# Reordering of key projections, value products and PSUM copies in the attention loop, and of the down products, widening copies and clock-keeping matmuls at the end of the FFN

A Trainium2 kernel in raw Bass, reviewed for correctness before it was run.

## The reference

~~~python
import numpy as np
import jax
import jax.numpy as jnp
def _softmax(x, axis=-1):
    return jax.nn.softmax(x, axis=axis)
def _gelu(x):
    return jax.nn.gelu(x, approximate=True)
def _silu(x):
    return jax.nn.silu(x)
def _sigmoid(x):
    return jax.nn.sigmoid(x)
def _layernorm(x, axis=-1, eps=1e-05):
    m = jnp.mean(x, axis=axis, keepdims=True)
    v = jnp.var(x, axis=axis, keepdims=True)
    return (x - m) / jnp.sqrt(v + eps)
def _scatter_add(tgt, idx, src, axis=0):
    return tgt.at[idx].add(src)
def _segment_sum(src, seg, n):
    return jax.ops.segment_sum(src, seg, n)
kernel_name = 'mk_adaln_attn_ffn_d1_seqx_r4_95f5b3'
def setup_inputs(seed: int=0):
    np.random.seed(seed)
    _w = jnp.asarray
    def _rec_inputs():
        import jax
        import jax.numpy as jnp
        _rk = jax.random.key(seed)
        x = -0.000125 + 0.9999 * jax.random.normal(jax.random.fold_in(_rk, 1), (64, 64, 256), jnp.float32)
        _lenS = 64 - jax.random.randint(jax.random.fold_in(_rk, 7), (64,), 0, max(1, 64 // 4) + 1, jnp.int32)
        _lenS2 = 64 - jax.random.randint(jax.random.fold_in(_rk, 8), (64,), 0, max(1, 64 // 4) + 1, jnp.int32)
        condB_deltat = jax.random.uniform(jax.random.fold_in(_rk, 11), (64,), jnp.float32, 0.0, 1.99976)
        itok_B_0_2 = jax.random.randint(jax.random.fold_in(_rk, 12), (64,), 0, 3, jnp.int32)
        return (x, condB_deltat, itok_B_0_2)
    x, condB_deltat, itok_B_0_2 = _rec_inputs()
    def _L0_cond_setup():
        import jax, jax.numpy as jnp
        import numpy as np
        B, F, T = (64, 64, 256)
        key = jax.random.key(seed)
        k1, k2, k3, k4 = jax.random.split(key, 4)
        x = jax.random.normal(k1, (B, 2 * F, T), dtype=jnp.float32)
        delta_t = jax.random.uniform(k2, (B,), dtype=jnp.float32, minval=0.5, maxval=2.0)
        amplitudes = jax.random.uniform(k3, (F,), dtype=jnp.float32, minval=0.7, maxval=1.3)
        frequencies = jax.random.uniform(k4, (F,), dtype=jnp.float32, minval=0.0, maxval=2.0 * np.pi)
        return {'x': x, 'delta_t': delta_t, 'amplitudes': amplitudes, 'frequencies': frequencies}
    _L0_cond_all = _L0_cond_setup()
    _L0_cond_in = {k: v for k, v in _L0_cond_all.items() if k in ('amplitudes', 'frequencies')}
    del _L0_cond_all
    def _L0_attn_setup():
        import jax, jax.numpy as jnp
        import numpy as np
        LN_EPS = 1e-05
        def _layernorm(x):
            mu = jnp.mean(x, axis=-1, keepdims=True)
            var = jnp.var(x, axis=-1, keepdims=True)
            return (x - mu) * jax.lax.rsqrt(var + LN_EPS)
        key = jax.random.key(seed)
        k1, k2, k3 = jax.random.split(key, 3)
        B, L, D = (2, 1024, 256)
        x = jax.random.normal(k1, (B, L, D), dtype=jnp.float32)
        W_qkv = jax.random.normal(k2, (3 * D, D), dtype=jnp.float32) * 0.02
        W_o = jax.random.normal(k3, (D, D), dtype=jnp.float32) * 0.02
        log_gamma = jnp.zeros((16,), dtype=jnp.float32)
        return {'x': x, 'W_qkv': W_qkv, 'W_o': W_o, 'log_gamma': log_gamma}
    _L0_attn_all = _L0_attn_setup()
    _L0_attn_in = {k: v for k, v in _L0_attn_all.items() if k in ('W_qkv', 'W_o', 'log_gamma')}
    del _L0_attn_all
    def _L0_cond2_setup():
        import jax, jax.numpy as jnp
        import numpy as np
        NEG_INF = -1e+30
        key = jax.random.key(seed)
        k1, k2, k3, k4, k5 = jax.random.split(key, 5)
        B, S, D, A = (16, 256, 256, 64)
        hidden = jax.random.normal(k1, (B, S, D), dtype=jnp.float32)
        W1 = jax.random.normal(k2, (D, A), dtype=jnp.float32) / np.sqrt(D)
        b1 = jax.random.normal(k3, (A,), dtype=jnp.float32) * 0.01
        v = jax.random.normal(k4, (A,), dtype=jnp.float32) / np.sqrt(A)
        prompt_type_ids = jax.random.randint(k5, (B,), 0, 3, dtype=jnp.int32)
        return {'hidden': hidden, 'W1': W1, 'b1': b1, 'v': v, 'prompt_type_ids': prompt_type_ids}
    _L0_cond2_all = _L0_cond2_setup()
    _L0_cond2_in = {k: v for k, v in _L0_cond2_all.items() if k in ('W1', 'b1', 'v')}
    del _L0_cond2_all
    def _L0_ffn_setup():
        import jax, jax.numpy as jnp
        import numpy as np
        QMAX = 127.0
        def _ste_round(v):
            return v + jax.lax.stop_gradient(jnp.round(v) - v)
        def _act_fake_quant(x, clip_factor):
            scale = jax.nn.sigmoid(clip_factor) * jnp.max(jnp.abs(x)) / QMAX
            return jnp.clip(_ste_round(x / scale), -QMAX - 1.0, QMAX) * scale
        def _weight_fake_quant(w):
            scale = jnp.max(jnp.abs(w), axis=1, keepdims=True) / QMAX
            return jnp.clip(_ste_round(w / scale), -QMAX - 1.0, QMAX) * scale
        key = jax.random.key(seed)
        k1, k2, k3, k4 = jax.random.split(key, 4)
        B, S, H, I = (8, 2048, 256, 704)
        return {'x': jax.random.normal(k1, (B, S, H), dtype=jnp.float32), 'clip_x': jnp.full((1,), 4.0, dtype=jnp.float32), 'clip_down': jnp.full((1,), 4.0, dtype=jnp.float32), 'w_gate': jax.random.normal(k2, (I, H), dtype=jnp.float32) * 0.02, 'w_up': jax.random.normal(k3, (I, H), dtype=jnp.float32) * 0.02, 'w_down': jax.random.normal(k4, (H, I), dtype=jnp.float32) * 0.02}
    _L0_ffn_all = _L0_ffn_setup()
    _L0_ffn_in = {k: v for k, v in _L0_ffn_all.items() if k in ('clip_x', 'clip_down', 'w_gate', 'w_up', 'w_down')}
    del _L0_ffn_all
    return {'x': x, 'condB_deltat': condB_deltat, 'itok_B_0_2': itok_B_0_2, 'L0_cond_amplitudes': _L0_cond_in['amplitudes'], 'L0_cond_frequencies': _L0_cond_in['frequencies'], 'L0_attn_W_qkv': _L0_attn_in['W_qkv'], 'L0_attn_W_o': _L0_attn_in['W_o'], 'L0_attn_log_gamma': _L0_attn_in['log_gamma'], 'L0_cond2_W1': _L0_cond2_in['W1'], 'L0_cond2_b1': _L0_cond2_in['b1'], 'L0_cond2_v': _L0_cond2_in['v'], 'L0_ffn_clip_x': _L0_ffn_in['clip_x'], 'L0_ffn_clip_down': _L0_ffn_in['clip_down'], 'L0_ffn_w_gate': _L0_ffn_in['w_gate'], 'L0_ffn_w_up': _L0_ffn_in['w_up'], 'L0_ffn_w_down': _L0_ffn_in['w_down']}
def reference(x, condB_deltat, itok_B_0_2, L0_cond_amplitudes, L0_cond_frequencies, L0_attn_W_qkv, L0_attn_W_o, L0_attn_log_gamma, L0_cond2_W1, L0_cond2_b1, L0_cond2_v, L0_ffn_clip_x, L0_ffn_clip_down, L0_ffn_w_gate, L0_ffn_w_up, L0_ffn_w_down):
    import jax
    import jax.numpy as jnp
    def _L0_cond_ref(x, delta_t, amplitudes, frequencies):
        import jax, jax.numpy as jnp
        import numpy as np
        B, F, T = (64, 64, 256)
        Bn = x.shape[0]
        Fn = amplitudes.shape[0]
        a = amplitudes[None, :] ** delta_t[:, None]
        ang = frequencies[None, :] * delta_t[:, None]
        c = a * jnp.cos(ang)
        s = a * jnp.sin(ang)
        xr = x.reshape(Bn, Fn, 2, -1)
        x0, x1 = (xr[:, :, 0], xr[:, :, 1])
        out0 = c[..., None] * x0 - s[..., None] * x1
        out1 = s[..., None] * x0 + c[..., None] * x1
        return jnp.stack([out0, out1], axis=2).reshape(x.shape)
    def _L0_attn_ref(x, W_qkv, W_o, log_gamma):
        import jax, jax.numpy as jnp
        import numpy as np
        LN_EPS = 1e-05
        def _layernorm(x):
            mu = jnp.mean(x, axis=-1, keepdims=True)
            var = jnp.var(x, axis=-1, keepdims=True)
            return (x - mu) * jax.lax.rsqrt(var + LN_EPS)
        B, L, D = x.shape
        H = log_gamma.shape[0]
        dk = D // H
        qkv = (x @ W_qkv.T).reshape(B, L, 3, H, dk)
        q, k, v = (qkv[:, :, 0], qkv[:, :, 1], qkv[:, :, 2])
        k = _layernorm(k)
        gamma = jax.nn.sigmoid(log_gamma).reshape(1, H, 1, 1)
        qT = jnp.transpose(q, (1, 0, 2, 3))
        kT = jnp.transpose(k, (1, 0, 2, 3))
        vT = jnp.transpose(v, (1, 0, 2, 3))
        def step(S, qkv_t):
            q_t, k_t, v_t = qkv_t
            S = gamma * S + v_t[..., :, None] * k_t[..., None, :]
            y_t = jnp.einsum('bhde,bhe->bhd', S, q_t)
            return (S, y_t)
        S0 = jnp.zeros((B, H, dk, dk), dtype=x.dtype)
        _, ys = jax.lax.scan(step, S0, (qT, kT, vT))
        y = jnp.transpose(ys, (1, 0, 2, 3)).reshape(B, L, D)
        return y @ W_o.T
    def _L0_cond2_ref(hidden, W1, b1, v, prompt_type_ids):
        import jax, jax.numpy as jnp
        import numpy as np
        NEG_INF = -1e+30
        B, S, D = hidden.shape
        attn_in = jnp.tanh(jnp.einsum('bsd,da->bsa', hidden, W1) + b1)
        scores = jnp.einsum('bsa,a->bs', attn_in, v)
        idx = jnp.arange(S)
        j = idx[:, None]
        l = idx[None, :]
        prefix_m = l <= j
        postfix_m = l >= j
        cloze_m = l != j
        pt = prompt_type_ids[:, None, None]
        mask = jnp.where(pt == 0, prefix_m[None], jnp.where(pt == 1, postfix_m[None], cloze_m[None]))
        masked_scores = jnp.where(mask, scores[:, None, :], NEG_INF)
        p = jax.nn.softmax(masked_scores, axis=-1)
        cnt = jnp.sum(mask, axis=-1).astype(hidden.dtype)
        pooled = jnp.einsum('bjl,bld->bjd', p, hidden) / cnt[..., None]
        return pooled
    def _L0_ffn_ref(x, clip_x, clip_down, w_gate, w_up, w_down):
        import jax, jax.numpy as jnp
        import numpy as np
        QMAX = 127.0
        def _ste_round(v):
            return v + jax.lax.stop_gradient(jnp.round(v) - v)
        def _act_fake_quant(x, clip_factor):
            scale = jax.nn.sigmoid(clip_factor) * jnp.max(jnp.abs(x)) / QMAX
            return jnp.clip(_ste_round(x / scale), -QMAX - 1.0, QMAX) * scale
        def _weight_fake_quant(w):
            scale = jnp.max(jnp.abs(w), axis=1, keepdims=True) / QMAX
            return jnp.clip(_ste_round(w / scale), -QMAX - 1.0, QMAX) * scale
        xq = _act_fake_quant(x, clip_x[0])
        gate = jnp.einsum('bsh,ih->bsi', xq, _weight_fake_quant(w_gate))
        up = jnp.einsum('bsh,ih->bsi', xq, _weight_fake_quant(w_up))
        h = _act_fake_quant(jax.nn.silu(gate) * up, clip_down[0])
        return jnp.einsum('bsi,hi->bsh', h, _weight_fake_quant(w_down))
    x = x + _L0_attn_ref(_L0_cond_ref(x, condB_deltat, L0_cond_amplitudes, L0_cond_frequencies), L0_attn_W_qkv, L0_attn_W_o, L0_attn_log_gamma)
    x = x + _L0_ffn_ref(_L0_cond2_ref(x, L0_cond2_W1, L0_cond2_b1, L0_cond2_v, itok_B_0_2), L0_ffn_clip_x, L0_ffn_clip_down, L0_ffn_w_gate, L0_ffn_w_up, L0_ffn_w_down)
    return x
_drawn_inputs = setup_inputs
def setup_inputs(seed=0):
    import zlib
    import numpy as np
    out = dict(_drawn_inputs(seed))
    spreads = {'L0_attn_log_gamma': (0.0, 0.8)}
    factors = {'L0_cond2_W1': 8.0,
     'L0_cond2_b1': 8.0,
     'L0_cond2_v': 8.0,
     'L0_ffn_w_gate': 8.0,
     'L0_ffn_w_up': 8.0,
     'L0_ffn_w_down': 8.0}
    for name, (base, spread) in spreads.items():
        noise = np.random.default_rng([zlib.crc32(name.encode()), seed]).standard_normal(out[name].shape)
        drawn = base * np.exp(spread * noise) if base else spread * noise
        out[name] = jnp.asarray(drawn.astype(out[name].dtype))
    for name, factor in factors.items():
        out[name] = (out[name] * factor).astype(out[name].dtype)
    return out
~~~

## The kernel before

This version passed the check below.

Parts that the change does not touch are left out, as marked.

~~~python
from contextlib import ExitStack
import numpy as np
import concourse.bass as bass
from concourse import mybir
ALU = mybir.AluOpType
ACT = mybir.ActivationFunctionType
AX = mybir.AxisListType
F32 = mybir.dt.float32
F32R = mybir.dt.float32r
BF16 = mybir.dt.bfloat16
I32 = mybir.dt.int32
I8 = mybir.dt.int8
P = 128
B, S, D = 64, 64, 256
NH, DK = 16, 16
NA = 64
NI = 704
TOK = B * S
DC = D // P
HC = NH // DC
QR = HC // 2
HW = D // 2
PP = 4
TG = PP * P
G = TOK // TG
NPAIR = TOK // P
IC = -(-NI // P)
LAST = IC - 1
IH = NI - LAST * P
TB = 1024
NB = TOK // TB
U = 2 * LAST + 1
V = LAST + 1
LENT = ((3, 5), (1, 3, 5), (1, 3, 5), (1, 3))
POOL_WIDENS = (1, 3, 5)
QMAX = 127.0
LN_EPS = 1e-5
NEG = 1e30
TWO_PI = 2.0 * np.pi
# ... lines 40 to 42 left out
ROUND = 1.5 * 2.0**23
RSQRT_SEED = float(0x5F3759DF)
NEWTON = 3
def build(nc, x, x_t, row, kinds, cols, w_qkv_t, w_o_t, w_o, w1, w_gate, w_up, w_down, out):
# ... lines 47 to 49 left out
    cs_dram = nc.dram_tensor("cs_dram", [2, TOK], F32).ap()
    x1_dram = nc.dram_tensor("x1_dram", [D, TOK], F32).ap()
    x1_u = x1_dram.rearrange("(c p) (n t) -> n p c t", p=P, t=512)
    with ExitStack() as ctx:
        def sb(name, shape, dt=F32):
            return ctx.enter_context(nc.sbuf_tensor(name, shape, dt))
        def sem(name):
            return ctx.enter_context(nc.semaphore(name))
        psum = ctx.enter_context(nc.psum_tensor("psum", [P, 8 * 512], F32))
# ... lines 59 to 92 left out
        at_raw = [0]
        def raw(rows, cols, dt=F32):
            n = rows * cols * (1 if dt == I8 else 4) // 4
            at_raw[0] += n
# ... lines 97 to 210 left out
        SMALL = 16 * 2
        S_BANK = [4, 5, 6, 7]
        NS = DC * QR
        Y_BANK = [[bank[4], bank[5]], [bank[6], bank[7]]]
        K_BANK, Q_BANK, V_BANK = bank[0:2], bank[2:4], bank[0:2]
# ... lines 216 to 280 left out
        def _(sp):
# ... lines 282 to 294 left out
            for i, w in ((1, w_up), (0, w_gate)):
                sp.dma_start(raw_gu[i][:, 0:LAST, :], w[0:LAST * P, :].rearrange("(i p) d -> p i d", p=P)).then_inc(ld_gu[i], 16)
                for b in range(2):
                    sp.dma_start(raw_gu[i][IH * b:IH * b + IH, LAST, :], w[LAST * P:NI, :]).then_inc(ld_gu[i], 16)
            sp.dma_start(raw_d, w_down.rearrange("(c p) i -> p c i", p=P)).then_inc(ld_d, 16)
            def rows(g):
                sp.wait_ge(rot_done, g)
                sp.dma_start(xinT, xt_g[g]).then_inc(xin_in, 16)
# ... lines 303 to 331 left out
            for u in range(2 * NB - 2):
                sp.wait_ge(fin_ok, DC * u + DC)
                sp.dma_start(out_u[u], pooledT[:, :, 512 * u:512 * u + 512]).then_inc(out_ok, 16)
            def last_out(u, c):
                sp.dma_start(out_u[u][:, c:c + 1, :], pooledT[:, c:c + 1, 512 * u:512 * u + 512]).then_inc(out_ok, 16)
            sp.wait_ge(fin_ok, 4 * (NB - 1) + 1)
            last_out(2 * NB - 2, 1)
            sp.wait_ge(fin_ok, 4 * (NB - 1) + 2)
            last_out(2 * NB - 1, 0)
            sp.wait_ge(fin_pool, 1)
            last_out(2 * NB - 2, 0)
            sp.wait_ge(fin_ok, 4 * (NB - 1) + 3)
            last_out(2 * NB - 1, 1)
            sp.wait_ge(out_ok, 16 * (2 * NB - 2 + 2 * DC))
        @block.gpsimd
        def _(pool):
# ... lines 348 to 446 left out
            for n in range(NB):
                for v in range(V):
                    if pool_widens(n, v):
                        m = span(v) // 512
                        wait_squeezed(pool, n, v)
                        pool.tensor_copy(hid_q[:, U * n + 2 * v:U * n + 2 * v + m, 0:512], h8[:, 2 * v:2 * v + m, :]).then_inc(hq_pool, 1)
            pool.wait_ge(scaled, 1)
            pool.wait_ge(x1_in_ok[2 * NB - 2], 16)
# ... lines 455 to 457 left out
        def _(act):
# ... lines 459 to 475 left out
            def gate_weights_last():
                act.wait_ge(gu_tr, 2)
                act.activation(gT[0][:, 1, :], gu_bank(0, 1)[:, 0:NI], ACT.Copy).then_inc(gate_w_ok, 1)
            def down_weights(part):
                act.wait_ge(d_tr, 1)
                if part == 0:
                    act.activation(dT[:, 0:4, :], bank[0][:, :].bitcast(BF16), ACT.Copy).then_inc(dT_ok, 1)
                    return
                last_rows = bank[1][:, :].bitcast(BF16)
                act.activation(dT[:, 4, :], last_rows[:, 0:D], ACT.Copy).then_inc(dT_ok, 1)
                for b in range(2):
                    half = slice(IH * b, IH * b + IH)
                    act.activation(dT[half, LAST, :], last_rows[half, D:2 * D], ACT.Copy).then_inc(dT_ok, 1)
            def k_copies(g, k):
                act.wait_ge(k_mm, DC * g + k + 1)
                act.activation(ksq[:, k, :], K_BANK[k][:, :], ACT.Square).then_inc(ksq_ok, 1)
# ... lines 492 to 545 left out
            act.activation(wT[:, 2, :, :], raw_qkv[:, :, 2 * D:3 * D], ACT.Copy).then_inc(w_ok, 1)
            act.wait_ge(ld_o, 16)
            act.activation(woT[:, :, :], raw_o, ACT.Copy).then_inc(w_ok, 1)
            k_copies(0, 0)
            k_copies(0, 1)
            act.wait_ge(cs_tr, 1)
            act.activation(cs_T[:, :], bank[4][0:2 * NPAIR, 0:P], ACT.Copy).then_inc(csT_ok, 1)
            act.wait_ge(dec_arg, 1)
            act.activation(decay, decay, ACT.Exp).then_inc(dec_exp, 1)
            q_copies(0, 0)
            q_copies(0, 1)
            for g in range(G):
                c = g - 1
                if g + 1 < G and g:
                    next_x(g + 1)
                if g:
                    x1_columns(c, 0)
                    x1_columns(c, 1)
                if g >= 2 and g < G:
                    weights_t(c - 1)
                if g:
                    hidden_tanh(c)
                if g >= 2:
                    pooled_rows(c - 1)
                if g:
                    exponents(c)
                if g == 0:
                    next_x(1)
                if g + 1 < G:
                    k_copies(g + 1, 0)
                y_copy(g, 0)
                if g + 1 < G:
                    k_copies(g + 1, 1)
                    q_copies(g + 1, 0)
                y_copy(g, 1)
                if g == G - 1:
                    weights_t(c)
                if g + 1 < G:
                    q_copies(g + 1, 1)
                if g == 0:
                    act.wait_ge(g_sc_ok[1], 1)
                    integers(raw_gu[1], gu_8[1], gu_ints[1], g_inv[:, 1, :], gu_int)
                if g == 1:
                    act.activation(clip_s[:, 0, :], clip, ACT.Exp, scale=-1.0).then_inc(lg_exp, 1)
                    act.wait_ge(d_sc_ok, 1)
                    integers(raw_d, d_8, d_ints[:, :, :], d_amax[:, 1, :], d_int)
                if g == 2:
                    act.wait_ge(g_sc_ok[0], 1)
                    integers(raw_gu[0], gu_8[0], gu_ints[0], g_inv[:, 0, :], gu_int)
            down_weights(1)
            hidden_tanh(G - 1)
            down_weights(0)
            exponents(G - 1)
            weights_t(G - 1)
            pooled_rows(G - 2)
            act.activation(table[:, :], f_col[:, :], ACT.Silu)
            gate_weights_last()
            pooled_rows(G - 1)
            def round_rows(i, k):
                if i == 2:
                    act.wait_ge(xq0_ok, DC)
                elif i > 2:
                    act.wait_ge(xq_ok, i - 2)
# ... lines 609 to 631 left out
            for n in range(NB):
                for v in range(V):
                    if dve_squeezes(n, v) or n == 0 and v == 0:
                        continue
                    if n:
                        wait_widened(act, n - 1, v)
                    act.activation(h8_flat[:, 1024 * v:1024 * v + span(v)], hid_step(n, v), ACT.Identity,
                                   scale=k_col[:, v:v + 1]).then_inc(h8_act, 1)
            act.wait_ge(dc_ok, 1)
            act.wait_ge(d_mm, 4 * (NB - 1) + 1)
            act.activation(silu_3[:, 0:512], bank[4 * ((NB - 1) % 2)][:, :], ACT.Identity, scale=d_col[:, 0:1]).then_inc(scaled, 1)
        @block.tensor
        def _(pe):
            pe.wait_ge(consts, 1)
            def parts(o, n, hi, lo, w_hi, w_lo, low_ready, signal, stationary_w):
                def mm(w, x, k, start=False, stop=False):
                    return pe.matmul(o, w(k), x(k), start=start, stop=stop) if stationary_w else pe.matmul(o, x(k), w(k), start=start, stop=stop)
                for k in range(n):
                    mm(w_hi, hi, k, start=(k == 0))
                    mm(w_lo, hi, k)
                low_ready()
                for k in range(n):
                    last = mm(w_hi, lo, k, stop=(k == n - 1))
                if signal is not None:
                    last.then_inc(signal, 1)
            def scores(g, c):
# ... lines 658 to 663 left out
                for p in range(PP):
                    for b in range(2):
                        t = p * P + b * S
                        for r in range(QR):
                            if c == 1 and p == 0 and b == 0:
                                pe.wait_ge(dec_done, NS * g + r + 1)
                            rows = slice(32 * r, 32 * r + 32)
                            mm = pe.matmul(bank[S_BANK[r]][S * b:S * b + S, p * P:p * P + P], kT[rows, c, t:t + S], qblk[rows, c, :, t:t + S],
                                           start=True, stop=True)
                            if p == PP - 1 and b == 1:
                                mm.then_inc(s_mm, 1)
            def values(g, half, i, c):
                if i == 0 and c == 0:
# ... lines 677 to 689 left out
            def project(g, p):
# ... lines 691 to 696 left out
                parts(o_bank(g, p // 2)[:, (p % 2) * D:(p % 2) * D + D], DC, lambda c: yT[:, c, tokens], lambda c: yT_lo[:, c, tokens],
                      lambda c: woT[:, c, :], lambda c: woT_lo[:, c, :], lambda: pe.wait_ge(yl_ok, 4 * g + 2 * (p // 2) + 2), o_mm if p % 2 else None, False)
            def pool_tokens(c):
                pe.wait_ge(pT_ok, c + 1)
                def mm(k, p, b):
                    rows = slice(S * b, S * b + S)
                    at_p = k * TG // 2 + p * S
# ... lines 704 to 741 left out
            def hidden_weights():
# ... lines 743 to 748 left out
                last.then_inc(w1o_mm, 1)
            def halves(k, w, tokens_of, start=False, stop=False):
                for h in range(2):
                    last = pe.matmul(w1_bank(G - 1)[NA * h:NA * h + NA, 0:TG // 2], w, tokens_of[:, k, TG // 2 * h:TG // 2 * (h + 1)],
# ... lines 753 to 765 left out
            def score_rows(c):
# ... lines 767 to 774 left out
                last.then_inc(sv_mm, 1)
            def keep_clock(times, o, w, rows):
                for _ in range(times):
                    pe.matmul(o, w[:, :], rows, start=True, stop=True)
            def gate_up_weights(i, c):
                o = gu_bank(i, c)
                for k in range(IC):
                    n = P if k < LAST else IH
                    last = pe.transpose(o[:, k * P:k * P + n], gu_ints[i][0:n, k, c * P:c * P + P], identb[0:n, 0:n])
                last.then_inc(gu_tr, 1)
            def down_weights(first):
                for k in range(first, first + 2):
                    n = P if k < LAST else IH
                    o = bank[0 if k < 4 else 1][:, :].bitcast(BF16)
                    for c in range(DC):
                        a = (k % 4) * D + c * P
                        last = pe.transpose(o[0:n, a:a + P], d_ints[:, c, k * P:k * P + n], identb[:, :])
                        if k == LAST:
                            last = pe.transpose(o[IH:2 * IH, a:a + P], d_ints[:, c, k * P:k * P + n], identb[:, :])
                if first + 2 == IC:
                    last.then_inc(d_tr, 1)
            def project_x(g, o, s, j, signal):
                cols = slice(j * P, j * P + P)
                parts(o[j][:, :], DC, lambda k: xT[:, k, :], lambda k: xT_lo[:, k, :], lambda k: wT[:, s, k, cols],
                      lambda k: wT_lo[:, s, k, cols], lambda: pe.wait_ge(xl_ok, DC * g + DC), signal, True)
            def project_half(g, o, s, j, step, signal):
                cols = slice(j * P, j * P + P)
                if step == 0:
                    pe.matmul(o[j][:, :], wT[:, s, 0, cols], xT[:, 0, :], start=True, stop=False)
                    pe.matmul(o[j][:, :], wT_lo[:, s, 0, cols], xT[:, 0, :], start=False, stop=False)
                    pe.matmul(o[j][:, :], wT[:, s, 1, cols], xT[:, 1, :], start=False, stop=False)
                else:
                    pe.matmul(o[j][:, :], wT_lo[:, s, 1, cols], xT[:, 1, :], start=False, stop=False)
                    pe.wait_ge(xl_ok, DC * g + DC)
                    pe.matmul(o[j][:, :], wT[:, s, 0, cols], xT_lo[:, 0, :], start=False, stop=False)
                    pe.matmul(o[j][:, :], wT[:, s, 1, cols], xT_lo[:, 1, :], start=False, stop=True).then_inc(signal, 1)
            def squares(g, k, half=None):
                if half != 1:
# ... lines 813 to 815 left out
                for p in range(PP) if half is None else range(2 * half, 2 * half + 2):
                    last = pe.matmul(scratch[:, 0, p * NH + k * HC:p * NH + k * HC + HC], ksq[:, k, p * P:p * P + P], hmask[:, :],
                                     start=True, stop=True)
                if k == DC - 1 and half != 0:
                    last.then_inc(var_mm, 1)
            def project_v(g):
# ... lines 822 to 825 left out
                for j in (0, 1) if g else (1, 0):
                    if g == 0 and j == 0:
                        pe.wait_ge(rs_ok, 1)
                    for p in range(2 * j, 2 * j + 2):
                        tokens = slice(p * P, p * P + P)
                        parts(V_BANK[j][:, (p % 2) * D:(p % 2) * D + D], DC, lambda k: xT[:, k, tokens], lambda k: xT_lo[:, k, tokens],
                              lambda k: wT[:, 2, k, :], lambda k: wT_lo[:, 2, k, :], lambda: None,
                              v_mm if p % 2 else None, False)
            keep_clock(14, bank[3][:, 0:P], ident, ident[:, :])
            pe.wait_ge(cs1_ok, 1)
            for k in range(2):
                for p in range(PP):
                    last = pe.transpose(bank[4 + k][:, p * P:p * P + P], cs[:, k, PP + p:PP + p + 1].to_broadcast([P, P]), ident[:, :])
            last.then_inc(csr_tr, 1)
            keep_clock(2, bank[3][:, 0:P], ident, ident[:, :])
            for k, half in enumerate((rot_left, rot_done)):
                pe.wait_ge(half, 1)
                for p in range(PP):
                    last = pe.transpose(bank[6 + k][:, p * P:p * P + P], xrot[:, p, k * P:k * P + P], ident[:, :])
                last.then_inc(xT_tr, 1)
                keep_clock(4, bank[3][:, 0:P], ident, ident[:, :])
            pe.wait_ge(xT_ok, DC)
            pe.wait_ge(wk_ok, 2)
# ... lines 849 to 856 left out
            squares(0, 1)
            project_x(0, Q_BANK, 0, 1, q_mm)
            for g in range(G):
                c = g - 1
                scores(g, 0)
                if g == 0:
                    pe.wait_ge(wl_ok, 3)
                project_v(g)
                if g:
                    x1_rows(c)
                scores(g, 1)
                if g == 0:
                    hidden_weights()
                    keep_clock(5, bank[3][:, 0:P], ident, ident[:, :])
                if g >= 2:
                    weights_turn(c - 1)
                if g:
                    hidden_layer(c)
                if g >= 2:
                    pe.wait_ge(v_ok, PP * g + PP)
                    pool_tokens(c - 1)
                if g:
                    score_rows(c)
                if g + 1 < G:
                    def values_pair(half, i):
                        values(g, half, i, 0)
                        values(g, half, i, 1)
                    def project_whole(o, s, j, signal):
                        project_half(g + 1, o, s, j, 0, signal)
                        project_half(g + 1, o, s, j, 1, signal)
                    values_pair(0, 0)
                    values_pair(0, 1)
                    pe.wait_ge(xT_ok, DC * (g + 1) + DC)
                    if g >= 2:
                        pe.wait_ge(pl_cp, 2 * c - 1)
                    project_whole(K_BANK, 1, 0, k_mm)
                    if g >= 2:
                        pe.wait_ge(pl_cp, 2 * c)
                    project_whole(K_BANK, 1, 1, k_mm)
                    values_pair(1, 0)
                    values_pair(1, 1)
                    if g:
                        pe.wait_ge(s_sub, g)
                    else:
                        pe.wait_ge(w1o_ok, 1)
                    squares(g + 1, 0)
                    project_whole(Q_BANK, 0, 0, q_mm)
                    squares(g + 1, 1)
                    project_whole(Q_BANK, 0, 1, q_mm)
                    for p in range(PP):
                        project(g, p)
                else:
                    for half in range(2):
                        for i in range(2):
                            for k in range(DC):
                                values(g, half, i, k)
                            if half == 0 and i == 0:
                                pe.wait_ge(d_int, 1)
                                pe.wait_ge(pl_cp, 2 * c)
                            if half == 0 or i == 0:
                                down_weights(2 * (2 * half + i))
                            if half == 0 and i == 1:
                                hidden_of_x()
                    project(g, 0)
                    hidden_of_y()
                    weights_turn(c)
                    project(g, 1)
            score_rows(G - 1)
            project(G - 1, 2)
            project(G - 1, 3)
            pe.wait_ge(dT_ok, 4)
            pool_tokens(G - 2)
            weights_turn(G - 1)
            pe.wait_ge(gu_int, 2)
            gate_up_weights(0, 0)
            pe.wait_ge(x1_done, 2 * G)
            pool_tokens(G - 1)
            gate_up_weights(0, 1)
# ... lines 935 to 941 left out
            x1_rows(G - 1)
            keep_clock(5, bank[1], identb, gT[0][:, 0, 0:512])
            def first_products():
                pe.wait_ge(gate_w_ok, 1)
                pe.wait_ge(gu_w_ok, 2)
                for half in range(2):
                    if half:
                        pe.wait_ge(xq_ok, 1)
                    for c in range(DC):
                        if half == 0:
                            pe.wait_ge(xq0_ok, c + 1)
                        for i in range(2):
                            o = gate_bank(0) if i == 0 else up_bank(0)
                            if i == 1 and half == 0:
                                if c == 0:
                                    pe.wait_ge(pl_cp, 2 * G)
                                else:
                                    pe.wait_ge(gu_w_ok, 3)
                            mm = pe.matmul(o[:, 512 * half:512 * half + 512], gT[i][:, c, 0:P], xq[:, c, 512 * half:512 * half + 512],
                                           start=(c == 0), stop=(c == DC - 1))
                            if half and c == DC - 1:
                                mm.then_inc((g_mm, u_mm)[i], 1)
            def products(n):
                for v in range(V):
                    if n == 0 and v == 0:
                        first_products()
                        continue
                    for i, done in ((0, g_mm), (1, u_mm)):
                        o = gate_bank(v) if i == 0 else up_bank(v)
# ... lines 971 to 973 left out
                            pe.wait_ge(x1T0_ok, G)
                            pe.wait_ge(x1T1_ok, G)
                        if V * n + v >= 2:
                            m, w = before(n, v, 2)
                            if i == 0:
                                pe.wait_ge(silu_ok, V * m + w + 1)
                            elif is_lent(m, w):
                                pe.wait_ge(up_ok, lent(m, w))
                            else:
                                pe.wait_ge(h_ok, own(m, w))
                        if v < LAST:
                            for half in range(2):
                                if v == 0 and i == 0 and half == 1:
                                    pe.wait_ge(xq_ok, 2 * n + 1)
                                for c in range(DC):
                                    mm = pe.matmul(o[:, 512 * half:512 * half + 512], gT[i][:, c, v * P:v * P + P],
                                                   xq[:, c, TB * n + 512 * half:TB * n + 512 * half + 512], start=(c == 0), stop=(c == DC - 1))
                        else:
                            for c in range(DC):
                                for b in range(2):
                                    mm = pe.matmul(o[IH * b:IH * b + IH, :], gT[i][:, c, LAST * P:NI],
                                                   xq[:, c, TB * n + 512 * b:TB * n + 512 * b + 512], start=(c == 0), stop=(c == DC - 1))
                        mm.then_inc(done, 1)
            for n in range(NB):
                products(n)
            def down(n):
                for v in range(V):
                    if n or v:
                        wait_widened(pe, n, v)
                    if v == LAST:
                        for c in range(DC):
                            for half in range(2):
                                rows = slice(IH * half, IH * half + IH)
                                pe.matmul(bank[4 * (n % 2) + 2 * half + c][:, :], dT[rows, LAST, c * P:c * P + P],
                                          hid_q[rows, U * n + U - 1, 0:512], start=False, stop=True).then_inc(d_mm, 1)
                        continue
                    for half in range(2):
                        if n == 0 and v == 0:
                            pe.wait_ge(hq_dve, half + 1)
                        for c in range(DC):
                            if v == 0 and n >= 2:
                                pe.wait_ge(fin_ok, 4 * (n - 2) + 2 * half + c + 1)
                            pe.matmul(bank[4 * (n % 2) + 2 * half + c][:, :], dT[:, v, c * P:c * P + P], hid_q[:, U * n + 2 * v + half, 0:512],
                                      start=(v == 0), stop=False)
            pe.wait_ge(h_ok, own(NB - 1, V - 1))
            pe.wait_ge(up_ok, lent(NB - 1, LENT[NB - 1][-1]))
            pe.wait_ge(silu_ok, V * NB)
            pe.wait_ge(dT_ok, 4)
            keep_clock(12, bank[7], identb, gT[0][:, 0, 0:512])
            every_row(bank[6], h_sc[:, 0:1], hm_ok, hm_all)
            keep_clock(5, bank[7], identb, gT[0][:, 0, 0:512])
            for n in range(NB):
                down(n)
        @block.vector
        def _(dve):
            count = [0]
            def link(ins):
                count[0] += 1
                ins.then_inc(dve_c, 1)
                dve.wait_ge(dve_c, count[0])
            dve.memset(v_rep[:, :, :], 0.0).then_inc(dve_c, 1)
            count[0] += 1
            dve.memset(vpad, 0.0).then_inc(zeros, 1)
            dve.wait_ge(consts, 1)
            dve.tensor_scalar(steps[:, :], steps[:, :], 0.0, None, ALU.max).then_inc(lg_ok, 1)
            dve.tensor_reduce(pmask[:, :], hmask[:, :].rearrange("p (r o) -> p o r", o=2), AX.X, ALU.add).then_inc(pmask_ok, 1)
            dve.wait_ge(ld_row, 16)
            for b in range(2):
                ins = dve.tensor_copy(dt_b[S * b:S * b + S, :], dt_all[S * b:S * b + S, :, b])
            ins.then_inc(ang_ok, 1)
            dve.wait_ge(ang_ok, 1)
            dve.wait_ge(ld_cols, 16)
            link(dve.tensor_scalar(ang[:, 0, :], dt_b[:, :], f_col, None, ALU.mult))
            link(dve.tensor_scalar(ang[:, 1, :], ang[:, 0, :], 1.0 / TWO_PI, ROUND, ALU.mult, ALU.add))
            link(dve.tensor_scalar(ang[:, 1, :], ang[:, 1, :], -ROUND, None, ALU.add))
            for part in (PI_1, PI_2, PI_3):
                link(dve.scalar_tensor_tensor(ang[:, 0, :], ang[:, 1, :], -part, ang[:, 0, :], ALU.mult, ALU.add))
            link(dve.tensor_scalar(ang[:, 2, :], ang[:, 0, :], 3.1415925, -3.1415925, ALU.min, ALU.max))
            link(dve.tensor_scalar(ang[:, 3, :], ang[:, 2, :], -1.0, None, ALU.mult))
            link(dve.tensor_tensor(ang[:, 3, :], ang[:, 3, :], ang[:, 2, :], ALU.min))
            dve.tensor_scalar(ang[:, 3, :], ang[:, 3, :], np.pi / 2, None, ALU.add).then_inc(ang_ok, 1)
            dve.tensor_scalar(lg[:, 4, :], lg_raw, -1.0, None, ALU.mult).then_inc(lg_abs, 1)
            dve.wait_ge(lg_abs, 1)
            dve.tensor_tensor(lg[:, 1, :], lg[:, 4, :], lg_raw, ALU.max).then_inc(lg_abs, 1)
# ... lines 1058 to 1060 left out
            link(dve.tensor_scalar(mean[:, :, :], mean[:, :, :], 1.0 / DK, None, ALU.mult))
            first, rest = slice(0, 2 * PP), slice(2 * PP, NPAIR)
            dve.wait_ge(pow_ok, 1)
            dve.wait_ge(trig_ok, 2)
# ... lines 1065 to 1106 left out
            def gu_weights(i, c):
                dve.wait_ge(gu_tr, (1, 2, 3, 4)[2 * i + c])
                dve.tensor_copy(gT[i][:, c, :], gu_bank(i, c)[:, 0:NI]).then_inc(gu_w_ok, 1)
            def scales(raw, amax, inv, signal):
                link(dve.tensor_reduce(amax, raw, AX.X, ALU.max, apply_absolute_value=True))
                link(dve.tensor_scalar(amax, amax, 1.0 / QMAX, None, ALU.mult))
                dve.reciprocal(inv, amax).then_inc(signal, 1)
# ... lines 1114 to 1156 left out
            def pooling_setup():
                for h in range(2):
                    rows = slice(NA * h, NA * h + NA)
                    dve.tensor_scalar(v_rep[rows, h, :], ones[rows, 0:S], v_col[rows, 0:1], None, ALU.mult).then_inc(v_rep_ok, 1)
                dve.tensor_copy(identb[:, :], ident[:, :]).then_inc(dve_c, 1)
                count[0] += 1
            N_LINKS = 2 + 3 * NEWTON
            C_LINKS = 5
# ... lines 1165 to 1184 left out
            def scale_v(g, p):
# ... lines 1186 to 1189 left out
                norm = rs[:, p * NH:p * NH + NH].rearrange("q (n o) -> q n o", o=2).unsqueeze(3).to_broadcast([P, NH // 2, 2, DK])
                dve.tensor_tensor(slots, rows, norm, ALU.mult).then_inc(v_ok, 1)
            def cstep(c, i, ins):
                ins.then_inc(cond_c, 1)
# ... lines 1194 to 1210 left out
            def largest_rows(c):
                dve.wait_ge(pl_cp, 2 * c + 2)
                dve.tensor_reduce(p_max[:, c:c + 1], pooledT[:, :, TG * c:TG * c + TG], AX.XY, ALU.max,
                                  apply_absolute_value=True).then_inc(pl_ok, 1)
            dve.wait_ge(base_ok, 2)
            dve.wait_ge(dec_exp, 1)
# ... lines 1217 to 1267 left out
            for b in range(2):
                dve.tensor_reduce(p_max[:, c + b:c + b + 1], pool_bank(c)[b][:, :], AX.X, ALU.max,
                                  apply_absolute_value=True).then_inc(pl_ok, 1)
            dve.wait_ge(pl_ok, G + 1)
            dve.tensor_reduce(x_sc[:, 0:1], p_max[:, 0:G + 1], AX.X, ALU.max).then_inc(xm_ok, 1)
# ... lines 1273 to 1292 left out
            def largest(n, v):
                made(dve, n, v)
                dve.tensor_reduce(h_max[:, n, v:v + 1], hid_step(n, v), AX.X, ALU.max, apply_absolute_value=True).then_inc(hm_done, 1)
            product(0, 0)
            largest(0, 0)
# ... lines 1298 to 1309 left out
                product(n, 2)
                largest(n, 0)
                largest(n, 1)
                product(n, 4)
                largest(n, 2)
                if not is_lent(n, 5):
                    product(n, 5)
                largest(n, 3)
            largest(NB - 1, 4)
            largest(NB - 1, 5)
            dve.wait_ge(hm_done, NB * V)
            link(dve.tensor_tensor(h_max[:, :, :], h_max[:, :, :], gu_x[:, 1, :].unsqueeze(1).to_broadcast([P, NB, V]), ALU.mult))
            dve.tensor_reduce(h_sc[:, 0:1], h_max[:, :, :].rearrange("p n v -> p (n v)"), AX.X, ALU.max).then_inc(hm_ok, 1)
            dve.wait_ge(hm_all, 1)
            link(dve.tensor_reduce(h_sc[:, 1:2], bank[6][:, 0:P], AX.X, ALU.max))
            link(dve.tensor_tensor(h_sc[:, 3:4], h_sc[:, 1:2], clip_s[:, 2, 1:2], ALU.mult))
            link(dve.reciprocal(h_sc[:, 4:5], h_sc[:, 3:4]))
            dve.tensor_scalar(k_col[:, :], gu_x[:, 1, :], h_sc[:, 4:5], None, ALU.mult).then_inc(hs_ok, 1)
            dve.wait_ge(hs_ok, 1)
            def squeeze(n, v):
                if n:
                    wait_widened(dve, n - 1, v)
                dve.tensor_scalar(h8_flat[:, 1024 * v:1024 * v + span(v)], hid_step(n, v), k_col[:, v:v + 1], None, ALU.mult).then_inc(h8_dve, 1)
            def widen(n, v):
                m = span(v) // 512
                wait_squeezed(dve, n, v)
                dve.tensor_copy(hid_q[:, U * n + 2 * v:U * n + 2 * v + m, 0:512], h8[:, 2 * v:2 * v + m, :]).then_inc(hq_dve, 1)
            def finish(n, i):
                half, c = i // DC, i % DC
                tile = pooledT[:, c, 1024 * n + 512 * half:1024 * n + 512 * half + 512]
                dve.wait_ge(d_mm, 4 * n + DC * c + half + 1)
                dve.wait_ge(x1_in_ok[2 * n + half], 16)
                dve.scalar_tensor_tensor(tile, bank[4 * (n % 2) + i][:, :], d_col[:, c:c + 1], tile, ALU.mult, ALU.add).then_inc(fin_ok, 1)
            dve.tensor_scalar(h8[:, 0, :], hid[:, 0, :], k_col[:, 0:1], None, ALU.mult).then_inc(h8_dve, 1)
            dve.wait_ge(h8_dve, 1)
            dve.tensor_copy(hid_q[:, 0, 0:512], h8[:, 0, :]).then_inc(hq_dve, 1)
            dve.wait_ge(h8_act, 1)
            dve.tensor_copy(hid_q[:, 1, 0:512], h8[:, 1, :]).then_inc(hq_dve, 1)
            squeeze(0, 2)
            widen(0, 1)
            widen(0, 2)
            dve.tensor_scalar(d_col[:, :], d_amax[:, 0, :], h_sc[:, 3:4], None, ALU.mult).then_inc(dc_ok, 1)
            widen(0, 4)
            dve.wait_ge(dc_ok, 1)
            for n in range(1, NB):
                squeeze(n, 1)
                widen(n, 0)
                finish(n - 1, 0)
                finish(n - 1, 1)
                widen(n, 2)
                finish(n - 1, 2)
                finish(n - 1, 3)
                widen(n, 4)
            for i in range(1, 4):
                finish(NB - 1, i)
_INS = {"x": "x", "x_t": "x", "kinds": "itok_B_0_2", "w_qkv_t": "L0_attn_W_qkv", "w_o_t": "L0_attn_W_o", "w_o": "L0_attn_W_o", "w1": "L0_cond2_W1",
        "w_gate": "L0_ffn_w_gate", "w_up": "L0_ffn_w_up", "w_down": "L0_ffn_w_down"}
_ROW = ("condB_deltat", "L0_attn_log_gamma", "L0_ffn_clip_x", "L0_ffn_clip_down")
_COLS = ("L0_cond_frequencies", "L0_cond_amplitudes", "L0_cond2_b1", "L0_cond2_v")
def kernel(**inputs):
    import numpy as _np
    import concourse.bacc as _bacc
    from concourse import mybir as _mybir
    from concourse.bass_utils import run_bass_kernel_spmd as _run
    nc = _bacc.Bacc("TRN2", target_bir_lowering=False, num_devices=1)
    arrays, args = {}, {}
    laid = {"row": _np.concatenate([_np.asarray(inputs[n]).reshape(-1) for n in _ROW]),
            "cols": _np.stack([_np.tile(_np.asarray(inputs[n]).reshape(-1), 2) for n in _COLS], axis=1)}
    for arg, name in [*_INS.items(), ("row", None), ("cols", None)]:
        a = laid[arg] if name is None else _np.asarray(inputs[name])
        a = _np.ascontiguousarray(a.reshape(-1, a.shape[-1]).T if arg.endswith("_t") else a)
        arrays[f"in_{arg}"] = a
        args[arg] = nc.dram_tensor(f"in_{arg}", a.shape, _mybir.dt.from_np(a.dtype), kind="ExternalInput").ap()
    args["out"] = nc.dram_tensor("out_0", (D, TOK), F32, kind="ExternalOutput").ap()
    build(nc, **args)
    r = _run(nc, [arrays], core_ids=[0])
    return _np.ascontiguousarray(_np.asarray(r.results[0]["out_0"]).T).reshape(B, S, D)
~~~

## The change

The change fills idle time on the tensor engine. In the attention loop the next group's key projections are issued ahead of the value products, the second half of the value products moves behind the first query projection, and the scalar engine copies both key banks before the first value bank. In the FFN tail the last block's down products take the narrow slice before the last wide one, so the four banks finish in the order in which they are consumed. Widening copies move ahead of the finishing adds, and the clock-keeping matmuls start before the waits instead of after them.

~~~diff
--- before.py
+++ after.py
@@ -572,11 +572,14 @@
                 if g == 0:
                     next_x(1)
                 if g + 1 < G:
                     k_copies(g + 1, 0)
+                    if g:
+                        k_copies(g + 1, 1)
                 y_copy(g, 0)
                 if g + 1 < G:
-                    k_copies(g + 1, 1)
+                    if g == 0:
+                        k_copies(g + 1, 1)
                     q_copies(g + 1, 0)
                 y_copy(g, 1)
                 if g == G - 1:
                     weights_t(c)
@@ -883,25 +886,28 @@
                         values(g, half, i, 1)
                     def project_whole(o, s, j, signal):
                         project_half(g + 1, o, s, j, 0, signal)
                         project_half(g + 1, o, s, j, 1, signal)
-                    values_pair(0, 0)
-                    values_pair(0, 1)
+                    if g == 0:
+                        values_pair(0, 0)
+                        values_pair(0, 1)
                     pe.wait_ge(xT_ok, DC * (g + 1) + DC)
                     if g >= 2:
                         pe.wait_ge(pl_cp, 2 * c - 1)
                     project_whole(K_BANK, 1, 0, k_mm)
                     if g >= 2:
                         pe.wait_ge(pl_cp, 2 * c)
                     project_whole(K_BANK, 1, 1, k_mm)
-                    values_pair(1, 0)
-                    values_pair(1, 1)
                     if g:
+                        values_pair(0, 0)
+                        values_pair(0, 1)
                         pe.wait_ge(s_sub, g)
                     else:
                         pe.wait_ge(w1o_ok, 1)
                     squares(g + 1, 0)
                     project_whole(Q_BANK, 0, 0, q_mm)
+                    values_pair(1, 0)
+                    values_pair(1, 1)
                     squares(g + 1, 1)
                     project_whole(Q_BANK, 0, 1, q_mm)
                     for p in range(PP):
                         project(g, p)
@@ -1000,31 +1006,51 @@
                 for v in range(V):
                     if n or v:
                         wait_widened(pe, n, v)
                     if v == LAST:
-                        for c in range(DC):
-                            for half in range(2):
-                                rows = slice(IH * half, IH * half + IH)
-                                pe.matmul(bank[4 * (n % 2) + 2 * half + c][:, :], dT[rows, LAST, c * P:c * P + P],
-                                          hid_q[rows, U * n + U - 1, 0:512], start=False, stop=True).then_inc(d_mm, 1)
+                        narrow_down(n, True)
                         continue
                     for half in range(2):
                         if n == 0 and v == 0:
                             pe.wait_ge(hq_dve, half + 1)
                         for c in range(DC):
                             if v == 0 and n >= 2:
                                 pe.wait_ge(fin_ok, 4 * (n - 2) + 2 * half + c + 1)
-                            pe.matmul(bank[4 * (n % 2) + 2 * half + c][:, :], dT[:, v, c * P:c * P + P], hid_q[:, U * n + 2 * v + half, 0:512],
-                                      start=(v == 0), stop=False)
+                            wide_down(n, v, half, c)
+            def wide_down(n, v, half, c):
+                return pe.matmul(bank[4 * (n % 2) + 2 * half + c][:, :], dT[:, v, c * P:c * P + P], hid_q[:, U * n + 2 * v + half, 0:512],
+                                 start=(v == 0), stop=(n == NB - 1 and v == V - 2))
+            def narrow_down(n, stop):
+                for c in range(DC):
+                    for half in range(2):
+                        rows = slice(IH * half, IH * half + IH)
+                        mm = pe.matmul(bank[4 * (n % 2) + 2 * half + c][:, :], dT[rows, LAST, c * P:c * P + P],
+                                       hid_q[rows, U * n + U - 1, 0:512], start=False, stop=stop)
+                        if stop:
+                            mm.then_inc(d_mm, 1)
+            def last_down(n):
+                for v in (0, 1, 2, 3, LAST, V - 2):
+                    wait_widened(pe, n, v)
+                    if v == LAST:
+                        narrow_down(n, False)
+                        continue
+                    for half in range(2):
+                        for c in range(DC):
+                            if v == 0:
+                                pe.wait_ge(fin_ok, 4 * (n - 2) + 2 * half + c + 1)
+                            mm = wide_down(n, v, half, c)
+                            if v == V - 2:
+                                mm.then_inc(d_mm, 1)
+            keep_clock(20, bank[7], identb, gT[0][:, 0, 0:512])
             pe.wait_ge(h_ok, own(NB - 1, V - 1))
             pe.wait_ge(up_ok, lent(NB - 1, LENT[NB - 1][-1]))
             pe.wait_ge(silu_ok, V * NB)
             pe.wait_ge(dT_ok, 4)
-            keep_clock(12, bank[7], identb, gT[0][:, 0, 0:512])
             every_row(bank[6], h_sc[:, 0:1], hm_ok, hm_all)
             keep_clock(5, bank[7], identb, gT[0][:, 0, 0:512])
-            for n in range(NB):
+            for n in range(NB - 1):
                 down(n)
+            last_down(NB - 1)
         @block.vector
         def _(dve):
             count = [0]
             def link(ins):
@@ -1336,9 +1362,9 @@
                 dve.tensor_copy(hid_q[:, U * n + 2 * v:U * n + 2 * v + m, 0:512], h8[:, 2 * v:2 * v + m, :]).then_inc(hq_dve, 1)
             def finish(n, i):
                 half, c = i // DC, i % DC
                 tile = pooledT[:, c, 1024 * n + 512 * half:1024 * n + 512 * half + 512]
-                dve.wait_ge(d_mm, 4 * n + DC * c + half + 1)
+                dve.wait_ge(d_mm, 4 * n + (i if n == NB - 1 else DC * c + half) + 1)
                 dve.wait_ge(x1_in_ok[2 * n + half], 16)
                 dve.scalar_tensor_tensor(tile, bank[4 * (n % 2) + i][:, :], d_col[:, c:c + 1], tile, ALU.mult, ALU.add).then_inc(fin_ok, 1)
             dve.tensor_scalar(h8[:, 0, :], hid[:, 0, :], k_col[:, 0:1], None, ALU.mult).then_inc(h8_dve, 1)
             dve.wait_ge(h8_dve, 1)
@@ -1353,14 +1379,14 @@
             dve.wait_ge(dc_ok, 1)
             for n in range(1, NB):
                 squeeze(n, 1)
                 widen(n, 0)
+                widen(n, 2)
                 finish(n - 1, 0)
                 finish(n - 1, 1)
-                widen(n, 2)
+                widen(n, 4)
                 finish(n - 1, 2)
                 finish(n - 1, 3)
-                widen(n, 4)
             for i in range(1, 4):
                 finish(NB - 1, i)
 _INS = {"x": "x", "x_t": "x", "kinds": "itok_B_0_2", "w_qkv_t": "L0_attn_W_qkv", "w_o_t": "L0_attn_W_o", "w_o": "L0_attn_W_o", "w1": "L0_cond2_W1",
         "w_gate": "L0_ffn_w_gate", "w_up": "L0_ffn_w_up", "w_down": "L0_ffn_w_down"}
~~~

## The check

The check is the build for the chip, then a run in the instruction-level simulator with its race detector on. The run must end, and the outputs must be finite and agree with the reference within bounds. The ways it can end:

A. it passes
B. a data race: two accesses to the same memory (SBUF, PSUM or DRAM) that nothing orders, a PSUM bank conflict among them
C. a semaphore race: a wait that different increments can meet, or an increment or clear that is not ordered with a wait and can change what the wait sees
D. deadlock or hang: instructions wait on each other for ever, whether the build finds the cycle, the simulator stops, or the run times out
E. NaN or inf turns up in an output or on the way
F. wrong values: finite, but they differ from the reference by more than the check allows
G. a read of memory that was never written or still holds another tile's data, or an access out of bounds
H. the build refuses the kernel: no space, an operand or instruction that the hardware rules do not allow, or a check of the builder such as low-precision accumulation
I. the chip stops the program with an error

## The review, before the run

**K banks against V banks (least trusted).** `K_BANK, Q_BANK, V_BANK = bank[0:2], bank[2:4], bank[0:2]`, so keys of group g+1 overwrite the PSUM that holds values of group g. DVE reads V in `scale_v` and signals `v_ok`. PE must see that signal before `project_whole(K_BANK, 1, 0, k_mm)`.

- g = 0: `values_pair(0, 0)` still comes first. It consumes the scaled values, so its omitted waits should cover `v_ok`. Safe.
- g >= 2: `pe.wait_ge(v_ok, PP * g + PP)` stands before `pool_tokens(c - 1)`, and the `pl_cp` waits follow. Safe.
- g = 1: the pool branch is skipped (`if g >= 2`), both `pl_cp` waits are skipped, and `values_pair(0, ·)` now comes after both K projections.

At g = 1, PE runs `scores(1,0)`, `project_v(1)`, `x1_rows(0)`, `scores(1,1)`, `hidden_layer(0)`, `score_rows(0)`, then `wait_ge(xT_ok, 6)`, then writes banks 0 and 1. `scores(1,1)` waits `dec_done` 9 to 12, which is only the first-half decay. The hidden and score steps appear to depend on ACT copies. `xT_ok` should come from ACT's `next_x(2)`, which of the value signals at most needs `v_mm`.

The explicit `v_ok` wait in the g >= 2 branch suggests that nothing earlier implies it. The `xl_ok` wait inside the projection comes after three matmuls have already written the bank. Before the change, `values_pair(0, ·)` supplied the order. Unless omitted DVE code places `scale_v(1)` ahead of something PE has awaited, this is an unordered DVE read against a PE write. The Trainium skill's PSUM page says accesses by two engines to one bank and quadrant must be kept apart by semaphores. Timing may hide the overlap, but a detector based on ordering would not.

**Deadlock in the loop.**
- The old ACT order already had `k_copies(g+1,0)` before `y_copy(g,0)`, so K0 cannot depend on the first y copy. K1 adds only `pl_cp` 2c, from `pooled_rows(c-1)`, earlier in ACT.
- `s_sub` should feed `exponents(c)`, which precedes the y copies, so it should not need `values(1)`.
- The old order also put Q0 before `y_copy(g,1)`, so `squares(g+1,0)` cannot wait on half 1.
- New ACT order k0, k1, y0, q0, y1, q1 matches PE order K0, K1, values 0, Q0, values 1, Q1. No cycle.

**`kT` and `ksq` overwritten earlier.** ACT waits `k_mm` for K1(g+1), which PE issues after `scores(g,1)` and `squares(g,1)`. Safe.

**Last down block.** NB = 4, V = 6.
- Order is 0, 1, 2, 3, 5, 4. `start` falls only at v = 0 and `stop` only at v = 4.
- `d_mm` has 12 increments before, then four in order 2·half + c = i. `finish(3, i)` waits 13 + i, and ACT waits 13 for bank 4. Correct.
- Blocks 0 to 2 keep index 2·c + half, and `finish` keeps it too.
- `wide_down` and `narrow_down` are defined before `down` is called.

**DVE tail.** `widen` stays in order 0, 2, 4 per block, so `hq_dve` counts hold. None of the moved copies needs a later finish. `fin_ok` order is unchanged. PE's `last_down` needs `fin_ok` 5 to 8, met in DVE trip n = 2. Safe.

**`keep_clock(20, bank[7], ...)` before the waits.** Product (3,5) uses 512 columns per operand. Before it PE has waited `silu_ok` and `up_ok` for (3,3), the previous user of that bank set. If the odd steps own banks 4–7 with the up pair at 6 and 7, bank 7 is already free. The layout is omitted, but `every_row(bank[6], ...)` staying behind the waits fits it.

**Build, shapes, numerics.** No allocation, dtype or shape changes. Only summation order in the last block changes.

Chances: A 0.35, B 0.53, C 0.02, D 0.05, E 0.01, F 0.02, G 0.01, H 0.01, I 0.00.

Forecast: B

## The result

The version failed with a data race.

~~~text
PsumBankConflict: PSUM bank conflict (core 0): PE WRITE(psum) and the earlier DVE READ(psum) both use PSUM bank 0, partitions 0-31, and nothing orders them: the earlier instruction is DVE instruction #107 and engine PE is only synchronized with DVE instructions through #105. Two engines may not access one 2048-byte PSUM bank within the same 32-partition quadrant at the same time, reads included and whether or not their bytes overlap (here partitions 0-127 on DVE and 0-127 on PE): the bank is one single-ported RAM per partition and the hardware does not arbitrate. On trn2 the NEFF runs to completion and NRT reports TRAINIUM_NC_ERROR_TYPE_PSUM_COLLISION (NRT_EXEC_COMPLETED_WITH_ERR, code 1004), a colliding read can return corrupted data and a colliding Activation or DVE write is mostly dropped; measured for every pairing of a PE write, an Activation read or write and a DVE read or write in one block, clean across quadrants and across banks. Order the two with a semaphore wait, or put them on different banks. (neuron-cc's scheduler fences such pairs, in a pass concourse does not run; Tile serializes the accesses to each PSUM bank.)
Prior Instruction I-4516 : DVE TensorTensor wait:S[v_mm]>=3 out=[dt.float32@arena_set+2560:[[22528, 128], [64, 8], [48, 2], [1, 16]]] in=[dt.float32@psum_set+256:[[4096, 128], [1, 256]], dt.float32@rs_set+16:[[64, 128], [1, 16], [0, 16]]] op=AluOpType.mult  update:S[v_ok]++1
Current Instruction I-1488 :  PE Matmult wait:S[xT_ok]>=6 out=[dt.float32@psum_set:[[4096, 128], [1, 512]]] in=[dt.float32r@xT_set:[[1024, 128], [1, 512]], dt.float32r@wT_set+512:[[1536, 128], [1, 128]]] start_tensor_calc=True stop_tensor_calc=False tile_size=(128, 128) tile_position=(0, 0) 
~~~

## The repair

A later version passed the same check. Against the failing version:

~~~diff
--- before.py
+++ after.py
@@ -887,18 +887,20 @@
                     def project_whole(o, s, j, signal):
                         project_half(g + 1, o, s, j, 0, signal)
                         project_half(g + 1, o, s, j, 1, signal)
                     if g == 0:
                         values_pair(0, 0)
                         values_pair(0, 1)
                     pe.wait_ge(xT_ok, DC * (g + 1) + DC)
                     if g >= 2:
                         pe.wait_ge(pl_cp, 2 * c - 1)
+                    elif g:
+                        pe.wait_ge(v_ok, PP * g + PP)
                     project_whole(K_BANK, 1, 0, k_mm)
                     if g >= 2:
                         pe.wait_ge(pl_cp, 2 * c)
                     project_whole(K_BANK, 1, 1, k_mm)
                     if g:
                         values_pair(0, 0)
                         values_pair(0, 1)
                         pe.wait_ge(s_sub, g)
                     else:
~~~

## Why

**The fault.** The change moved `values_pair(0, 0)` and `values_pair(0, 1)` behind both key projections for trips g = 1 to 6. The key projections write the PSUM that DVE may still be reading: `K_BANK, Q_BANK, V_BANK = bank[0:2], bank[2:4], bank[0:2]`.

**The two instructions, counted out.** Both belong to trip g = 1.

- The PE instruction waits `S[xT_ok]>=6`. The code has `pe.wait_ge(xT_ok, DC * (g + 1) + DC)` with DC = 2, so 6 gives g = 1. Its operand `wT_set+512` is s = 1, k = 0, j = 0, and it has start True and stop False. It is therefore the first matmul of `project_whole(K_BANK, 1, 0, k_mm)`, writing columns 0 to 511 of bank 0.
- The DVE instruction is a `scale_v` multiply with `S[v_mm]>=3`. `project_v` raises `v_mm` once per odd p, so twice a group. Group 0 ends at 2, and 3 is the first signal of g = 1, which covers j = 0 and bank 0. The operand `rs_set+16` is `p * NH` with p = 1, and `psum_set+256` is the second half of the same bank.

The projection overwrites all 512 columns of the bank, the 256 that this multiply reads among them. Sharing a bank is not the only problem: the bytes overlap.

**Why nothing orders them.** In the kernel before, the four value products of half 0 stood between `project_v(g)` and the projection. They consume the scaled values, and that version passed.

After the change, at g = 1:

- the branch holding `pe.wait_ge(v_ok, PP * g + PP)` is skipped, because it is guarded by `if g >= 2`;
- both `pl_cp` waits are skipped by the same guard;
- `xT_ok` gives no knowledge of the multiply. The tool says PE is synchronised with DVE only through #105, and the read is #107.

For g = 2 to 6 the `v_ok` wait comes before the projections. For g = 0 the value products still come first. At g = 7 no next group is projected. That leaves the single trip g = 1.

**The repair.** It adds two lines:

```
elif g:
    pe.wait_ge(v_ok, PP * g + PP)
```

They take effect only at g = 1 and wait for 8. `scale_v` raises `v_ok` once per p, four per group, so 8 means all four multiplies of group 1 have finished. Standing before the first key projection, the wait covers bank 1 and p = 2, 3 as well. It is a wait on completion of the reads, so it cures the hazard and does not merely quiet the detector.

Nothing else differs between the failing version and the one that passed. The ACT copy order, the `last_down` order, the moved `widen` calls and the earlier `keep_clock(20, ...)` are all kept, and they have no part in this failure.

**Not settled.** What instructions #105 and #106 are, and where the `scale_v` calls stand in DVE's program, is in lines left out. Whether a smaller wait for bank 0 alone, with another before bank 1, would also pass is not run.

## On a chip

Yes, it could do harm: the code lets PE overwrite columns that DVE still has to read, so the scaled values of group 1 could hold key projections. If the two overlap in time, the Trainium skill's PSUM page says the hardware does not arbitrate: the run ends with status 1004 and colliding reads mostly return wrong data. Whether they meet in time on a chip is not shown.

## The review in hindsight

The review was right, in letter, trip, banks and engines. What decided it was checking the projection's ordering separately for each trip: g = 0 keeps the value products first, g >= 2 has the explicit `v_ok` wait, and "g = 1: the pool branch is skipped (`if g >= 2`), both `pl_cp` waits are skipped, and `values_pair(0, ·)` now comes after both K projections."

Its second good step was to reject the nearby waits one by one. It judged that `xT_ok` should come from work needing, of the value signals, at most `v_mm`, and noted that `xl_ok` inside the projection arrives after matmuls have already written the bank; it counted three, and the code has four. The message names the first of those matmuls, waiting on `xT_ok` at 6 as the review computed.

It kept 0.35 on a pass because the position of `scale_v(1)` on DVE is in lines left out, which was a fair reserve. The other parts it closed, the ACT order, the down order, `widen` and `keep_clock`, are unchanged in the version that passed.

## What to carry to other kernels

When an instruction that consumes data is moved behind a write that reuses the same PSUM bank, look for the ordering it used to supply: its wait may have protected the reuse as well as the data. Check the replacement order for every trip of the loop, the early trips above all, because waits under guards such as `if g >= 2` are absent there. A semaphore that says the bank was filled does not say that its reader has finished.
